# A change to a kernel

A Trainium2 kernel in raw Bass. Each change is traced through the code before it is run; then its result is given, and at the end why.

## The inputs

The reference program's inputs, by name, type and shape:

~~~text
L0_attn_x: float32 [4, 1024, 256]
L0_attn_norm_scale: float32 [256]
L0_attn_w_in: float32 [256, 1024]
L0_attn_conv_w: float32 [4, 1, 512]
L0_attn_conv_b: float32 [512]
L0_attn_A_log: float32 [512, 16]
L0_attn_D: float32 [512]
L0_attn_w_xproj: float32 [512, 48]
L0_attn_w_dt: float32 [16, 512]
L0_attn_b_dt: float32 [512]
L0_attn_w_out: float32 [512, 256]
L0_ffn_norm_weight: float32 [256]
L0_ffn_router_w: float32 [8, 256]
L0_ffn_sw1: float32 [256, 1024]
L0_ffn_sb1: float32 [1024]
L0_ffn_sw2: float32 [1024, 256]
L0_ffn_sb2: float32 [256]
L0_ffn_ew1: float32 [8, 256, 1024]
L0_ffn_eb1: float32 [8, 1024]
L0_ffn_ew2: float32 [8, 1024, 256]
L0_ffn_eb2: float32 [8, 256]
~~~

## The kernel

This version passes the check below. Parts that the changes do not touch are left out, as marked.

~~~python
from contextlib import ExitStack
import concourse.bass as bass
from concourse import mybir
ALU = mybir.AluOpType
ACT = mybir.ActivationFunctionType
F32 = mybir.dt.float32
I32 = mybir.dt.int32
U32 = mybir.dt.uint32
AX_X = mybir.AxisListType.X
ds = bass.ds
P = 128
TC = 512
NSUB = TC // P
class Chain:
    def __init__(self, eng, sem):
        self.eng, self.sem, self.before, self.n = eng, sem, 0, 0
    def start(self, before):
        self.before, self.n = before, 0
    def done(self, instruction):
        instruction.then_inc(self.sem, 1)
        self.n += 1
        return self
    def wait(self):
        self.eng.wait_ge(self.sem, self.before + self.n)
def build(nc, x, norm_scale, w_in, conv_w, conv_b, A_log, D_skip, w_xproj, w_dt, b_dt, w_out,
          norm_weight, router_w, sw1, sb1, sw2, sb2, ew1, eb1, ew2, eb2, out):
    NB, L, D = x.shape
    T = NB * L
    NT = T // TC
    HALVES = L // TC
    NSUBS = T // P
    DI = w_in.shape[1] // 2
    CH = DI // P
    N = A_log.shape[1]
    R = w_dt.shape[0]
    K = conv_w.shape[0]
    DC = D // P
    E, H = eb1.shape
    HC = H // P
    O = ew2.shape[2]
    TOPK = 2
    MC = 2 * CH
    NR = 4
    GJ = P // NR
    NF = N * GJ // P
    NG = N // NF
    NQ = CH * NF
# ... lines 48 to 56 left out
    acc_dram = nc.dram_tensor("acc_dram", [T, O], F32).ap()
# ... lines 58 to 74 left out
    with ExitStack() as whole:
        def sem(name):
            return whole.enter_context(nc.semaphore(name))
        def alloc(ctx):
            return lambda name, shape, dt=F32: ctx.enter_context(nc.sbuf_tensor(name, shape, dt))
        sb = alloc(whole)
        big = sb("big", [P, E * HC * O])
        assert 2 * 2 * NR * TC + 4 * NR * TC == E * HC * O == NT * TOPK * NSUB * D and NSUBS * D == 2 * 2 * NR * TC
        ident = sb("ident", [P, P])
        vecs = sb("vecs", [P, NV])
# ... lines 85 to 89 left out
        w_out_s = sb("w_out_s", [P, CH, D])
# ... lines 91 to 93 left out
        hT2 = sb("hT2", [P, 2, 2, 2 * P])
# ... lines 95 to 99 left out
        SE = NSUB * E
# ... lines 101 to 114 left out
        spread = sb("spread", [P, 3, 2, NSUB])
        nbias = sb("nbias", [P, 2, 2, NSUB])
        less_half = sb("less_half", [P, NSUBS])
# ... lines 118 to 123 left out
        psH = whole.enter_context(nc.psum_tensor("psH", [P, NR, TC], F32))
        psA = whole.enter_context(nc.psum_tensor("psA", [P, 2, TC], F32))
        psP = whole.enter_context(nc.psum_tensor("psP", [P, 2, TC], F32))
        psY, psS = psA[:, 0, :], psA[:, 1, :]
        def vec(name, i=0):
            a = vec_at[name] + i
            return vecs[:, a:a + 1]
        half = E * HC * O // 2
        rep = big[:, 0:half].rearrange("p (a w r t) -> p a w r t", a=2, w=2, r=NR)
        NX = 4
# ... lines 134 to 143 stand in the diff
        sb = alloc(stage1)
        xnT = sb("xnT", [P, DC, TC])
        w_in_s = sb("w_in_s", [P, DC, 2 * DI])
        w_xp_s = sb("w_xp_s", [P, CH, R + 2 * N])
        w_dt_s = sb("w_dt_s", [R, DI])
        convd = sb("convd", [P, K * CH, P])
        skipd = sb("skipd", [P, CH, P])
        gsum = sb("gsum", [P, GJ])
        A_q = sb("A_q", [P, CH, NR, NF])
        carry = sb("carry", [P, CH * NF, NR])
        rstd1 = sb("rstd1", [P, NSUBS])
        xr = sb("xr", [P, NSUB, D])
        xraw = sb("xraw", [P, 2, TC + K - 1])
        halo_s = sb("halo_s", [P, CH, K - 1])
        no_halo = sb("no_halo", [P, K - 1])
        xs = sb("xs", [P, 2, CH, TC])
        spe = sb("spe", [P, 2, TC])
        spr = sb("spr", [P, 2, TC])
        ud = sb("ud", [P, 2, 2, TC])
        proj = sb("proj", [R + 2 * N, TC])
        B4 = sb("B4", [P, NF, TC])
# ... lines 165 to 183 left out
        mvf = sb("mvf", [P, NT, NSUB, 2])
        scf = sb("scf", [P, NT, 4, NSUB])
        stage3.close()
# ... lines 187 to 193 stand in the diff
        s_ms = sem("s_ms")
        s_halo0 = sem("s_halo0")
        s_gsum = sem("s_gsum")
        s_diag = sem("s_diag")
        s_bn = sem("s_bn")
        s_neg = sem("s_neg")
        s_ssq = sem("s_ssq")
        s_half = sem("s_half")
        s_rstd = sem("s_rstd")
        s_xs0 = sem("s_xs0")
        s_first = sem("s_first")
        s_u0 = sem("s_u0")
# ... lines 206 to 209 left out
        halo_ready = sem("halo_ready")
        bcw_done = sem("bcw_done")
        b_here = [sem(f"b_here{i}") for i in range(NF)]
        c_here = [sem(f"c_here{i}") for i in range(NF)]
        xs_ready = sem("xs_ready")
        res_ready = sem("res_ready")
        sp_act = sem("sp_act")
        sp_pool = sem("sp_pool")
        u_ready = sem("u_ready")
        ud_out = [sem(f"ud_out{i}") for i in range(2)]
        rep_here = [sem(f"rep_here{i}") for i in range(2)]
        bx_ready = sem("bx_ready")
        dA_ready = sem("dA_ready")
# ... lines 223 to 229 left out
        s_rw = sem("s_rw")
# ... lines 231 to 233 left out
        rwT_full = sem("rwT_full")
        rwT_ready = sem("rwT_ready")
# ... lines 236 to 278 left out
        PE_STEPS = {0: ([("D", 2, 0)], [("D", 3, 0), ("I", 7, 0)]),
# ... lines 280 to 285 left out
                    7: ([("N", 6, -2)], [("C", 3, 1)]),
                    8: ([("N", 7, -2)], [("X", 0, 1)]),
                    9: ([("D", 0, 1)], [("D", 1, 1), ("R", 0, -1), ("R", 1, -1)]),
                    10: ([], [("L", 0, -1), ("U", 0, -1)]),
                    11: ([("U", 1, -1)], [("I", 4, 1)]),
                    12: ([("U", 2, -1)], [("N", 0, -1)]),
# ... lines 292 to 299 stand in the diff
                [(use, i, NT - 1) for use, i in [("U", 0), ("U", 1), ("N", 0), ("P", 0)]] +
                [(use, i + d, NT - 1) for i in range(1, 7) for use, d in (("U", 1), ("N", 0))] + [("N", 7, NT - 1)])
        def pe_step(k, n):
            parts = tuple([(use, i, k + d) for use, i, d in part if 0 <= k + d < NT] for part in PE_STEPS[n])
            if k == 0 and n == 0:
                parts = (parts[0], [("D", 3, 0), ("I", CH, 0), ("I", CH + 1, 0)])
# ... lines 306 to 323 left out
        def evacuated(eng, k, *uses):
            for use in uses:
                eng.wait_ge(p_free[bank_of(k, use)], PLACE[k, use] // 2 + 1)
# ... lines 327 to 330 left out
        def settled(eng):
            eng.sem_inc(s_passed, 1)
        def after(eng, sem, count):
            if not isinstance(count, int) or count > 0:
                eng.wait_ge(sem, count)
        def stage1_over(eng):
            for i in range(2):
                eng.wait_ge(p_free[i], (USES + 1 - i) // 2)
# ... lines 339 to 345 stand in the diff
        UPS = 2 * PAIRS
        SCATTERS = 16 * TOPK * NSUB
        @block.gpsimd
        def _(pool):
            nc.gpsimd.memset(ident[:], 0.0).then_inc(s_const, 1)
# ... lines 351 to 368 left out
            def input_chunk(k, c):
                g, j = k * CH + c, c % 2
                pool.wait_ge(sp_act, 6 * (g // 2) + 6)
                evacuated(pool, k, ("D", c))
                nc.gpsimd.tensor_tensor(spe[:, j], spe[:, j], ud[:, j, 0], ALU.subtract).then_inc(sp_pool, 1)
                nc.gpsimd.tensor_tensor(spr[:, j], spr[:, j], ud[:, j, 1], ALU.add).then_inc(sp_pool, 1)
                pool.wait_ge(sp_pool, 3 * g + 2)
                nc.gpsimd.tensor_tensor(ud[:, j, 0], spr[:, j], spe[:, j], ALU.add).then_inc(sp_pool, 1)
                pool.wait_ge(sp_pool, 3 * g + 3)
                pool.wait_ge(xs_ready, k + 1)
                nc.gpsimd.tensor_tensor(ud[:, j, 1], ud[:, j, 0], xs[:, k % 2, c], ALU.mult).then_inc(u_ready, 1)
            def input_step(k, q):
# ... lines 381 to 387 stand in the diff
                    pool.wait_ge(y_acc, summed(Q - NX))
                nc.gpsimd.tensor_tensor(X[:, Q % NX], rep[:, g % 2, 1],
                                        B4[:, f:f + 1, :].broadcast_to([P, NR, TC]),
                                        ALU.mult).then_inc(bx_ready, 1)
            link = Chain(pool, p_link)
            def roots(k):
                pool.wait_ge(v_ready, k + 1)
                nc.gpsimd.tensor_scalar(spread[:, 0, 1], mv[:, :, 1], 1e-5, None, ALU.add)
                link.done(nc.gpsimd.tensor_scalar(spread[:, 1, 1], mv[:, :, 1], 1e-5, 1e-8, ALU.add, ALU.mult)).wait()
                link.done(nc.gpsimd.tensor_tensor(spread[:, 0, 0], spread[:, 1, 1], mv[:, :, 1], ALU.add)).wait()
                link.done(nc.gpsimd.tensor_tensor(spread[:, 2], spread[:, 0],
                                                  less_half[:, 0:2 * NSUB].rearrange("p (a s) -> p a s", a=2),
                                                  ALU.pow)).wait()
# ... lines 401 to 438 left out
            nc.gpsimd.memset(less_half[:], -0.5).then_inc(s_half, 1)
            nc.gpsimd.memset(less_one[:], -1.0).then_inc(s_half, 1)
            pool.wait_ge(s_half, 2)
            pool.wait_ge(s_ms, 1)
# ... lines 443 to 457 stand in the diff
                        place(k - 2)
                    if k >= 2 and q in SCATTER_AT:
# ... lines 460 to 488 left out
            for k in range(NT):
                pool.wait_ge(con_here[k], TOPK * 16)
                nc.gpsimd.tensor_tensor(con[:, k, 0], con[:, k, 0], con[:, k, 1], ALU.add).then_inc(both_ready, 1)
        @block.sync
# ... lines 493 to 509 stand in the diff
            def load_b(k, f):
                sp.wait_ge(bcw_done, 16 * (k + 1))
                after(sp, bx_ready, (k - 1) * NQ + NQ - NF + f + 1)
                for i in range(NG):
                    row = i * NF + f
                    sp.dma_start(B4[i * GJ:(i + 1) * GJ, f, :],
                                 bc_dram[k % 2][row:row + 1, :].broadcast_to([GJ, TC])).then_inc(b_here[f], 16)
            def load_c(k, f):
                sp.wait_ge(bcw_done, 16 * (k + 1))
                if k:
                    sp.wait_ge(hc_ready, products(k * NQ - NF + f, NR - 1))
                for i in range(NG):
                    row = N + i * NF + f
                    sp.dma_start(C4[i * GJ:(i + 1) * GJ, f, :],
                                 bc_dram[k % 2][row:row + 1, :].broadcast_to([GJ, TC])).then_inc(c_here[f], 16)
            def store_ud(k, c):
                sp.wait_ge(u_ready, k * CH + c + 1)
# ... lines 527 to 533 stand in the diff
                for i in range(NG):
                    sp.dma_start(rep[i * GJ:(i + 1) * GJ, g % 2], src).then_inc(rep_here[g % 2], 16)
            def rows_of(k):
                return x_rows[:, k * NSUB:(k + 1) * NSUB, :]
            def load_xr(k):
                pwait(sp, k - 1, ("T", DC - 1))
                sp.dma_start(xr[:], rows_of(k)).then_inc(xr_here, 16)
            def load_x(k):
# ... lines 542 to 544 left out
                sp.dma_start(xrow[:, k % 2, :, 0:D], rows_of(k)).then_inc(x_here[k % 2], 16)
            def store_acc(k, h):
                sp.wait_ge(acc_done, 4 * k + 2 * h + 2)
                to = acc_dram[k * TC + h * 2 * P:k * TC + (h + 1) * 2 * P, :]
# ... lines 549 to 564 stand in the diff
            for k in range(NT):
                if k:
                    load_rep(k, 1)
# ... lines 568 to 658 left out
        def _(act):
            act.wait_ge(s_x, 16)
            for t in range(NSUB):
                nc.scalar.activation(junk1, x0[:, t, :], ACT.Square,
                                     accum_out=rstd1[:, t:t + 1]).then_inc(s_ssq, 1)
                act.wait_ge(s_ssq, t + 1)
            act.wait_ge(s_vecT, 1)
            nc.scalar.activation(vecs[:], psP[:, 0, 0:NV], ACT.Copy).then_inc(s_vecs, 1)
            act.wait_ge(s_vecs, 1)
            def read(k, use, out_, func, rows=P, **kw):
                src = pwait(act, k, use)[0:rows, :]
# ... lines 670 to 676 stand in the diff
                if s == NSUB - 1:
                    ins.then_inc(xr_ready, 1)
            def read_rows(k, d):
                read(k, ("T", d), xnT[:, d, :], ACT.Copy, scale=vec("norm_scale", d))
            def read_in(k, m):
                if m >= CH:
                    read(k, ("I", m), res[:, k % 2, m - CH, :], ACT.Copy)
                    return
# ... lines 685 to 691 stand in the diff
                else:
                    act.wait_ge(halo_ready, (k - 1) * 2 * CH + 2 * m + 2)
                nc.scalar.activation(xraw[:, m % 2, 0:K - 1], halo_s[:, m, :] if half else no_halo[:],
                                     ACT.Copy).then_inc(halo_ready, 1)
                read(k, ("I", m), xraw[:, m % 2, K - 1:], ACT.Copy)
                evacuated(act, k, ("I", m))
                nc.scalar.activation(halo_s[:, m, :], xraw[:, m % 2, TC:TC + K - 1], ACT.Copy).then_inc(halo_ready, 1)
            def read_conv(k, c):
                if c == 0 and k >= 2:
                    act.wait_ge(u_ready, (k - 1) * CH)
                    act.wait_ge(y_acc, (k - 1) * NQ)
                read(k, ("C", c), xs[:, k % 2, c, :], ACT.Identity, bias=vec("conv_b", c))
            def log_and_exp():
                act.preload_act_table_set("natural_log_exp_and_others")
# ... lines 706 to 713 left out
            def read_proj(k):
                if k:
                    act.wait_ge(bcw_done, 16 * k)
                read(k, ("X", 0), proj[:], ACT.Copy, rows=R + 2 * N)
            def dt_abs(k, c):
                g, j = k * CH + c, c % 2
                after(act, u_ready, g - 1)
                src = pwait(act, k, ("D", c))
                nc.scalar.activation(spe[:, j], src, ACT.Abs, bias=vec("b_dt", c)).then_inc(sp_act, 1)
            def dt_relu(k, c):
                read(k, ("D", c), spr[:, c % 2], ACT.Relu, bias=vec("b_dt", c))
            def dt_exp(k, h):
                act.wait_ge(sp_act, 6 * (2 * k + h) + 2)
                nc.scalar.activation(spe[:], spe[:], ACT.Exp, scale=-1.0).then_inc(sp_act, 1)
# ... lines 728 to 734 stand in the diff
            def dt_less_one(k, h):
                act.wait_ge(sp_act, 6 * (2 * k + h) + 5)
                nc.scalar.activation(ud[:, :, 0], ud[:, :, 0], ACT.Copy, bias=-1.0).then_inc(sp_act, 1)
            def dt_in(k, c):
                dt_abs(k, c)
                dt_relu(k, c)
            def normalize(k, i):
# ... lines 742 to 744 left out
                for s in range(2 * i, 2 * i + 2):
                    row = xrow[:, k % 2, s, 0:D]
                    ins = nc.scalar.activation(row, row, ACT.Identity, scale=spread[:, 2, 0, s:s + 1],
                                               bias=nbias[:, k % 2, 0, s:s + 1])
# ... lines 749 to 751 left out
            def read_logits(k):
                src = pwait(act, k, ("L", 0))[:, 0:SE]
# ... lines 754 to 757 left out
            def read_slots(k):
                src = pwait(act, k, ("P", 0))[:, 0:SE + E]
                nc.scalar.activation(pk[:, 2 * SE:], src, ACT.Copy).then_inc(p_free[bank_of(k, ("P", 0))], 1)
            def relu_up(k, i):
                src = pwait(act, k, ("U", i))
                after(act, o_done, k * UPS + i - 1)
                for m in range(2):
                    ins = nc.scalar.activation(hT2[:, i % 2, m, :], src[:, m * 2 * P:(m + 1) * 2 * P], ACT.Relu,
                                               bias=vec("sb1", (i % PER_HALF) * 2 + m))
# ... lines 767 to 798 left out
            def keep_state(Q, r):
                k, q = Q // NQ, Q % NQ
                if Q >= 0 and k % HALVES == 0:
                    last = psH[:, r, TC - 1:TC]
                    nc.scalar.activation(carry[:, q, r:r + 1], last, ACT.Copy).then_inc(carry_done, 1)
                    act.wait_ge(carry_done, (k // HALVES) * NQ * NR + q * NR + r + 1)
            def decay(k, q, r):
# ... lines 806 to 812 stand in the diff
                nc.scalar.activation(psH[:, r, :], rep[:, g % 2, 0, r, :], ACT.Exp,
# ... lines 814 to 853 stand in the diff
            relu_up(NT - 2, 6)
            relu_up(NT - 2, 7)
            normalize(NT - 1, 0)
# ... lines 857 to 866 left out
            def scale_rows(i, par):
                act.wait_ge(T_done, i + 1)
                for d in range(DC):
                    ins = nc.scalar.activation(nTb[:, par, d, :], psP[:, 0, d * P:(d + 1) * P], ACT.Copy,
                                               scale=vec("norm_weight", d))
# ... lines 872 to 900 left out
            def finish4(k):
                act.wait_ge(nb4_ready, k + 1)
                for s in range(NSUB):
                    row = xall[:, k * NSUB + s, :]
                    ins = nc.scalar.activation(row, row, ACT.Identity, scale=scf[:, k, 2, s:s + 1],
                                               bias=scf[:, k, 3, s:s + 1])
# ... lines 907 to 912 left out
        @block.vector
        def _(dve):
# ... lines 915 to 957 stand in the diff
                dve.wait_ge(dA_ready, Q * NR + r + 1)
                start = carry[:, q, r:r + 1] if k % HALVES else 0.0
                nc.vector.tensor_tensor_scan(psH[:, r, :], psH[:, r, :], X[:, Q % NX, r, :], start,
                                             ALU.mult, ALU.add).then_inc(scan_done, 1)
            def output_step(Q, r):
                f = Q % NF
                if Q % NQ < NF:
                    dve.wait_ge(c_here[f], 64 * (Q // NQ + 1))
                dve.wait_ge(scan_done, Q * NR + r + 1)
                nc.vector.tensor_tensor(X[:, Q % NX, r, :], psH[:, r, :], C4[:, f, :],
                                        ALU.mult).then_inc(hc_ready, 1)
# ... lines 969 to 974 left out
            link = Chain(dve, d_link)
            def residual(k, j):
                src = pwait(dve, k, ("O", j)).rearrange("p (s d) -> p s d", s=2)
# ... lines 978 to 1004 left out
            def add_rows(k, h, i):
# ... lines 1006 to 1009 left out
                nc.vector.scalar_tensor_tensor(out=ob[:, i, :], in0=xrow[:, k % 2, s, 0:D], scalar=nbias[:, k % 2, 1, s:s + 1],
                                               in1=psS[:, i * O:(i + 1) * O], op0=ALU.mult,
                                               op1=ALU.add).then_inc(acc_done, 1)
# ... lines 1013 to 1018 left out
            def parts(k, at):
                for part, d, *which in DVE_STEPS.get(at, []):
                    if 0 <= k + d < NT:
# ... lines 1022 to 1034 stand in the diff
                add_rows(NT - 2, 0, i)
            gate(NT - 1, CH - 1)
            for j in range(2):
# ... lines 1038 to 1072 left out
            def add_b1(i, par):
                e = dve.value_load(block_exp[0:1, ds(i, 1)], min_val=0, max_val=E - 1)
                for a in range(2):
                    dve.wait_ge(A_done, i * 2 + (a + 1))
                    bias = vecs[:, ds(e * HC + (vec_at["eb1"] + a * (HC // 2)), HC // 2)]
# ... lines 1078 to 1148 left out
        def _(pe):
            pe.wait_ge(s_const, 2)
            pe.wait_ge(s_vec, 16 * len(vec_parts))
            nc.tensor.transpose(psP[0:P, 0, 0:NV], vrows[0:NV, :], ident[0:NV, 0:NV]).then_inc(s_vecT, 1)
# ... lines 1153 to 1157 left out
            def transposes(k, d):
                pe.wait_ge(xr_ready, k + 1)
                dst = fill(k, ("T", d))
                for s in range(NSUB):
                    ins = nc.tensor.transpose(dst[:, s * P:(s + 1) * P], xr[:, s, d * P:(d + 1) * P], ident[:])
                ins.then_inc(p_full, 1)
            def in_proj(k, m):
# ... lines 1165 to 1172 stand in the diff
                ins.then_inc(p_full, 1)
            def conv(k, c):
# ... lines 1175 to 1190 stand in the diff
                    ins = nc.tensor.matmul(dst[0:R + 2 * N, :], w_xp_s[:, c, :], xs[:, k % 2, c, :],
                                           start=(c == 0), stop=(c == CH - 1))
                ins.then_inc(p_full, 1)
            def dt_proj(k, c):
                dst = fill(k, ("D", c))
# ... lines 1196 to 1198 left out
            def rows_up(k, d):
                dst = fill(k, ("R", d))
# ... lines 1201 to 1204 left out
            def router(k, _):
                dst = fill(k, ("L", 0))
# ... lines 1207 to 1214 left out
            def positions(k, _):
                dst = fill(k, ("P", 0))
# ... lines 1217 to 1228 left out
            def up(k, i):
                dst = fill(k, ("U", i))
# ... lines 1231 to 1239 left out
            def down(k, i):
# ... lines 1241 to 1248 left out
                for j in range(2):
                    for t in range(2):
                        ins = nc.tensor.matmul(psS[:, t * O:(t + 1) * O], hT2[:, i % 2, j, t * P:(t + 1) * P],
                                               sw2_s[:, 2 * p + j, :], start=False,
                                               stop=(p == PER_HALF - 1 and j == 1), skip_group_check=True)
                ins.then_inc(o_done, 1)
# ... lines 1255 to 1260 stand in the diff
            def add_state(Q):
                g, f = Q // NF, Q % NF
                if f == 0:
                    skip(g // CH, g % CH)
                for r in range(NR):
                    pe.wait_ge(hc_ready, products(Q, r))
                    ins = nc.tensor.matmul(psY[r * GJ:(r + 1) * GJ, :], gsum[:], X[:, Q % NX, r, :],
                                           start=False, stop=(f == NF - 1), skip_group_check=True)
                ins.then_inc(y_acc, 1)
# ... lines 1270 to 1275 stand in the diff
                    for c in range(CH):
                        ins = nc.tensor.matmul(dst[:, i * D:(i + 1) * D], res[:, k % 2, c, s * P:(s + 1) * P],
                                               w_out_s[:, c, :], start=(c == 0), stop=(c == CH - 1))
                ins.then_inc(p_full, 1)
            WORK = {"T": transposes, "I": in_proj, "C": conv, "X": x_proj, "D": dt_proj, "O": out_proj,
                    "R": rows_up, "L": router, "P": positions, "U": up, "N": down}
# ... lines 1282 to 1293 stand in the diff
                    first, rest = pe_step(k, n)
                    Q = k * NQ + n
                    work(first)
                    if k < NT or (k == NT and n == 0):
                        if Q:
# ... lines 1299 to 1368 left out
~~~

## The check

Each version is built for the chip and then run in the instruction-level simulator with its race detector on. The run must end, and the outputs must be finite and agree with the reference within bounds. A version can fail by a data race, a semaphore race, a deadlock, NaN or inf, wrong values, a read of memory that it has not written, or a refusal by the build. The simulator fills memory that was never written with NaN and refuses most reads of bytes that still belong to an earlier tile.

## Change 1, to the kernel above

~~~diff
--- before.py
+++ after.py
@@ -134,10 +134,14 @@
         X = big[:, half:].rearrange("p (n r t) -> p n r t", n=NX, r=NR)
         x0 = big[:, 0:half].rearrange("p (t d) -> p t d", d=D)
         vrows = X[:, 0, 0, 0:P]
-        st1 = X[:, 1, 0, 0:NSUBS * 6].rearrange("p (t s) -> p t s", s=6)
-        mv1 = X[:, 1, 1, 0:NSUBS * 2].rearrange("p (t s) -> p t s", s=2)
+        st1 = hT2[:, 0, 0, 0:NSUBS * 6].rearrange("p (t s) -> p t s", s=6)
+        mv1 = hT2[:, 0, 1, 0:NSUBS * 2].rearrange("p (t s) -> p t s", s=2)
         junk1 = X[:, 2, 0, 0:D]
-        rw = X[0:E, 3, 0, 0:D]
+        rw = X[0:E, 1, 2, 0:D]
+        pickr = X[:, 1, 3, :].rearrange("p (r m) -> p r m", r=NR)
+        xraw0 = big[:, half + (2 * NR + 1) * TC:half + (2 * NR + 1) * TC + CH * (TC + 8)].rearrange(
+            "p (c t) -> p c t", c=CH)
+        MIX = CH - 1
         ew2_s = big[:].rearrange("p (e c o) -> p e c o", e=E, c=HC)
         con = big[:].rearrange("p (k j s d) -> p k j s d", k=NT, j=TOPK, s=NSUB)
         stage1 = ExitStack()
@@ -187,7 +191,17 @@
         s_const = sem("s_const")
         s_x = sem("s_x")
         s_xr = sem("s_xr")
+        s_win = sem("s_win")
         s_w1 = sem("s_w1")
+        s_wx = sem("s_wx")
+        s_wout = sem("s_wout")
+        s_xr2 = sem("s_xr2")
+        s_x0read = sem("s_x0read")
+        s_mixed = sem("s_mixed")
+        s_diag2 = sem("s_diag2")
+        s_spread = sem("s_spread")
+        s_rep0 = sem("s_rep0")
+        s_prod0 = sem("s_prod0")
         s_vecT = sem("s_vecT")
         s_vecs = sem("s_vecs")
         s_vec = sem("s_vec")
@@ -292,8 +306,7 @@
                     13: ([("N", 1, -1)], [("U", 3, -1), ("I", 5, 1)]),
                     14: ([("N", 2, -1)], [("U", 4, -1), ("I", 6, 1)]),
                     15: ([("U", 5, -1)], [("N", 3, -1), ("P", 0, -1)])}
-        PE_FIRST = [("T", 0), ("T", 1), ("I", 0), ("I", 1), ("C", 0), ("I", 2), ("C", 1), ("I", 3), ("C", 2), ("C", 3),
-                    ("X", 0), ("D", 0), ("D", 1)]
+        PE_FIRST = [("T", 0), ("T", 1), ("I", 0), ("I", 1), ("I", 2), ("I", 3), ("C", MIX), ("X", 0), ("D", 0), ("D", 1)]
         LAST = ([("O", 0, NT - 1), ("O", 1, NT - 1)] +
                 [(use, i, NT - 2) for use, i in [("N", 4), ("U", 6), ("N", 5), ("U", 7)]] +
                 [("R", 0, NT - 1), ("R", 1, NT - 1), ("L", 0, NT - 1), ("N", 6, NT - 2), ("N", 7, NT - 2)] +
@@ -339,7 +352,11 @@
         def stage3_over(eng):
             for i in range(2):
                 eng.wait_ge(eo_out[i], 16 * ((NBLK + 1 - i) // 2))
-        W1_DMAS = 4
+        SPREADS = [(0, 0), (1, 0), (0, 1), (1, 1), (0, 2), (0, 3), (1, 2), (1, 3)]
+        COPIES = [(0, 0), (0, 1), (1, 0), (0, 2), (1, 1), (0, 3), (1, 2), (1, 3)]
+        MID = 2 * NR * TC * 2 // (2 * D)
+        FIRST_ROWS = 11
+        LAST_ROWS = 4
         SETUP2 = 8
         PAIRS = HC // 2
         PER_HALF = PAIRS
@@ -381,7 +398,9 @@
                 c, f = q // NF, q % NF
                 g, Q = k * CH + c, k * NQ + q
                 if f == 0:
-                    pool.wait_ge(rep_here[g % 2], 64 * (g // 2 + 1))
+                    pool.wait_ge(rep_here[g % 2], 64 * ((g + 1) // 2))
+                if Q == 1:
+                    pool.wait_ge(s_rep0, 2 * NR)
                 if c == 0:
                     pool.wait_ge(b_here[f], 64 * (k + 1))
                 if Q >= NX:
@@ -443,15 +462,26 @@
             nc.gpsimd.tensor_tensor(rstd1[:, 0:NSUB], rstd1[:, 0:NSUB], less_half[:, 0:NSUB],
                                     ALU.pow).then_inc(s_rstd, 1)
             pool.wait_ge(s_ms, 2)
-            nc.gpsimd.tensor_tensor(rstd1[:, NSUB:], rstd1[:, NSUB:], less_half[:, NSUB:],
+            nc.gpsimd.tensor_tensor(rstd1[:, NSUB:MID], rstd1[:, NSUB:MID], less_half[:, NSUB:MID],
                                     ALU.pow).then_inc(s_rstd, 1)
+            pool.wait_ge(s_first, 4)
+            link.done(nc.gpsimd.tensor_scalar(ud[:, 1, 0], spe[:, 1], 1.0, None, ALU.add)).wait()
+            link.done(nc.gpsimd.tensor_scalar(ud[:, 1, 0], ud[:, 1, 0], 1.0, None, ALU.subtract)).wait()
             pool.wait_ge(u_ready, 1)
             pool.sem_inc(sp_pool, 3)
             input_chunk(0, 1)
             pool.wait_ge(rwT_full, 1)
             for k in range(NT):
                 for q in range(NQ):
-                    input_step(k, q)
+                    if k or q:
+                        input_step(k, q)
+                    if k == 0 and q == 1:
+                        pool.wait_ge(s_prod0, NR)
+                        pool.sem_inc(bx_ready, 1)
+                    if k == 0 and q == 9:
+                        pool.wait_ge(s_ms, 3)
+                        nc.gpsimd.tensor_tensor(rstd1[:, MID:], rstd1[:, MID:], less_half[:, MID:],
+                                                ALU.pow).then_inc(s_rstd, 1)
                     if q in (4, 6):
                         input_chunk(k, q // 2)
                     if k >= 2 and q == 3:
@@ -493,17 +523,19 @@
         def _(sp):
             x_rows = xt.rearrange("(t p) d -> p t d", p=P)
             sp.dma_start(x0[:, 0:NSUB, :], x_rows[:, 0:NSUB, :]).then_inc(s_x, 16)
+            w_in_rows = w_in.rearrange("(c p) n -> p c n", p=P)
+            sp.dma_start(w_in_s[:, :, 0:DI], w_in_rows[:, :, 0:DI]).then_inc(s_win, 16)
             for name, src, n in vec_parts:
                 sp.dma_start(vrows[vec_at[name]:vec_at[name] + n, :], src).then_inc(s_vec, 16)
-            sp.dma_start(w_in_s[:], w_in.rearrange("(c p) n -> p c n", p=P)).then_inc(s_w1, 16)
-            sp.dma_start(w_xp_s[:], w_xproj.rearrange("(c p) n -> p c n", p=P)).then_inc(s_w1, 16)
-            sp.dma_start(w_dt_s[:], w_dt).then_inc(s_w1, 16)
-            sp.dma_start(w_out_s[:], w_out.rearrange("(c p) n -> p c n", p=P)).then_inc(s_w1, 16)
+            sp.dma_start(x0[:, NSUB:MID, :], x_rows[:, NSUB:MID, :]).then_inc(s_xr, 16)
+            sp.dma_start(w_xp_s[:], w_xproj.rearrange("(c p) n -> p c n", p=P)).then_inc(s_wx, 16)
+            sp.dma_start(w_dt_s[:], w_dt).then_inc(s_wx, 16)
+            sp.dma_start(rw, router_w).then_inc(s_rw, 16)
+            sp.dma_start(x0[:, MID:, :], x_rows[:, MID:, :]).then_inc(s_xr2, 16)
             a_rows = A_log.rearrange("(m j) (i f) -> i j m f", j=GJ, f=NF)
             for i in range(NG):
                 sp.dma_start(A_q[i * GJ:(i + 1) * GJ].rearrange("j c r f -> j (c r) f"), a_rows[i]).then_inc(s_A, 16)
-            sp.dma_start(x0[:, NSUB:, :], x_rows[:, NSUB:, :]).then_inc(s_xr, 16)
-            sp.dma_start(rw, router_w).then_inc(s_rw, 16)
+            sp.dma_start(w_in_s[:, :, DI:], w_in_rows[:, :, DI:]).then_inc(s_w1, 16)
             def store_bc(k):
                 evacuated(sp, k, ("X", 0))
                 sp.dma_start(bc_dram[k % 2], proj[R:R + 2 * N, :]).then_inc(bcw_done, 16)
@@ -527,7 +559,7 @@
                 sp.dma_start(ud_dram[k % 2, c], ud[:, c % 2]).then_inc(ud_out[c % 2], 16)
             def load_rep(k, c):
                 g = k * CH + c
-                sp.wait_ge(ud_out[c % 2], 16 * (g // 2 + 1))
+                sp.wait_ge(ud_out[c % 2], 16 * ((g + 1) // 2))
                 after(sp, bx_ready, (g - 2) * NF + NF)
                 after(sp, dA_ready, ((g - 2) * NF + NF) * NR)
                 src = ud_dram[k % 2, c].rearrange("(r j) w t -> j w r t", j=GJ)
@@ -549,16 +581,18 @@
                 sp.dma_start(to.rearrange("(s p) d -> p s d", p=P), ob[:]).then_inc(acc_out, 16)
             load_xr(1)
             store_bc(0)
-            for f in range(NF):
-                load_b(0, f)
-            store_ud(0, 0)
-            sp.wait_ge(s_bn, NSUBS - NSUB)
-            load_rep(0, 0)
+            load_b(0, 0)
             load_c(0, 0)
+            load_b(0, 1)
+            load_c(0, 1)
             store_ud(0, 1)
-            for f in range(1, NF):
-                load_c(0, f)
+            load_b(0, 2)
+            sp.wait_ge(s_x0read, 1)
             load_rep(0, 1)
+            load_c(0, 2)
+            load_b(0, 3)
+            load_c(0, 3)
+            sp.dma_start(w_out_s[:], w_out.rearrange("(c p) n -> p c n", p=P)).then_inc(s_wout, 16)
             sp.dma_start(sw1_s[:], sw1.rearrange("(c p) n -> p c n", p=P)).then_inc(s_w2, 16)
             sp.dma_start(sw2_s[:], sw2.rearrange("(c p) n -> p c n", p=P)).then_inc(s_w2, 16)
             sp.dma_start(sb2_s[:], sb2.rearrange("(a n) -> a n", a=1)).then_inc(s_w2, 16)
@@ -670,7 +704,7 @@
                 nc.scalar.activation(out_, src, func, **kw).then_inc(p_free[bank_of(k, use)], 1)
             def norm_row(k, s):
                 if s == 0:
-                    act.wait_ge(s_rstd, 2)
+                    act.wait_ge(s_rstd, 2 if (k + 1) * NSUB <= MID else 3)
                     act.wait_ge(xr_here, 16 * k)
                 at = k * NSUB + s
                 ins = nc.scalar.activation(xr[:, s, :], xr[:, s, :], ACT.Copy, scale=rstd1[:, at:at + 1])
@@ -685,7 +719,7 @@
                 half = k % HALVES
                 if m >= 2:
                     pwait(act, k, ("C", m - 2))
-                elif k:
+                elif k > 1:
                     pwait(act, k - 1, ("C", m + 2))
                 if half == 0:
                     act.wait_ge(s_halo0, 1)
@@ -728,7 +762,7 @@
             def dt_ln(k, h):
                 act.wait_ge(sp_act, 6 * (2 * k + h) + 3)
                 for j in range(2):
-                    after(act, ud_out[j], 16 * (2 * k + h))
+                    after(act, ud_out[j], 16 * (2 * k + h - 1 + j))
                 nc.scalar.activation(ud[:, :, 1], spe[:], ACT.Ln, bias=1.0).then_inc(sp_act, 1)
             def dt_one_plus(k, h):
                 nc.scalar.activation(ud[:, :, 0], spe[:], ACT.Copy, bias=1.0).then_inc(sp_act, 1)
@@ -806,7 +840,9 @@
                 c, f = q // NF, q % NF
                 g, Q = k * CH + c, k * NQ + q
                 if f == 0 and r == 0:
-                    act.wait_ge(rep_here[g % 2], 64 * (g // 2 + 1))
+                    act.wait_ge(rep_here[g % 2], 64 * ((g + 1) // 2))
+                if Q == 1 and r == 0:
+                    act.wait_ge(s_rep0, 2 * NR)
                 if Q:
                     act.wait_ge(hc_ready, products(Q - 1, r))
                 keep_state(Q - 1, r)
@@ -814,40 +850,73 @@
                                      scale=A_q[:, c, r, f:f + 1]).then_inc(dA_ready, 1)
             for d in range(DC):
                 read_rows(0, d)
+            nc.scalar.activation(junk1[:, 0:1], vecs[:, 0:1], ACT.Silu)
+            def read_first(m):
+                read(0, ("I", m), xraw0[:, m, K - 1:K - 1 + TC], ACT.Copy)
+                evacuated(act, 0, ("I", m))
+                nc.scalar.activation(halo_s[:, m, :], xraw0[:, m, TC:TC + K - 1], ACT.Copy).then_inc(halo_ready, 2)
+            def conv_weights(c):
+                for j in range(K):
+                    nc.scalar.activation(convd[:, j * CH + c, :], ident[:], ACT.Copy,
+                                         scale=vec("conv_w", j * CH + c)).then_inc(s_diag2, 1)
+            def silu_first(c):
+                if c == MIX:
+                    evacuated(act, 0, ("C", MIX))
+                else:
+                    act.wait_ge(s_mixed, K * (c + 1))
+                nc.scalar.activation(xs[:, 0, c], xs[:, 0, c], ACT.Silu).then_inc(s_xs0 if c < CH - 1 else xs_ready, 1)
+            read_first(0)
+            conv_weights(0)
+            read_first(1)
+            silu_first(0)
+            read_first(2)
+            conv_weights(1)
+            read_first(3)
+            silu_first(1)
+            conv_weights(2)
+            silu_first(2)
+            read_conv(0, MIX)
+            silu_first(MIX)
+            log_and_exp()
             act.wait_ge(s_A, 16 * NG)
             nc.scalar.activation(A_q[:], A_q[:], ACT.Exp).then_inc(s_neg, 1)
-            read_in(0, 0)
-            read_in(0, 1)
-            for c in range(CH):
-                read_conv(0, c)
-                if c + 2 < CH:
-                    read_in(0, c + 2)
-                evacuated(act, 0, ("C", c))
-                nc.scalar.activation(xs[:, 0, c], xs[:, 0, c], ACT.Silu).then_inc(s_xs0 if c < CH - 1 else xs_ready, 1)
-            log_and_exp()
-            read_proj(0)
-            dt_in(0, 0)
-            dt_in(0, 1)
-            dt_exp(0, 0)
-            act.wait_ge(sp_act, 3)
-            nc.scalar.activation(ud[:, 0, 1], spe[:, 0], ACT.Ln, bias=1.0).then_inc(s_first, 1)
-            nc.scalar.activation(ud[:, 0, 0], spe[:, 0], ACT.Copy, bias=1.0).then_inc(s_first, 1)
-            act.wait_ge(s_first, 2)
-            nc.scalar.activation(ud[:, 0, 0], ud[:, 0, 0], ACT.Copy, bias=-1.0).then_inc(s_first, 1)
-            nc.scalar.activation(ud[:, 1, 1], spe[:, 1], ACT.Ln, bias=1.0).then_inc(sp_act, 1)
-            nc.scalar.activation(ud[:, 1, 0], spe[:, 1], ACT.Copy, bias=1.0).then_inc(sp_act, 1)
-            act.wait_ge(sp_act, 5)
-            nc.scalar.activation(ud[:, 1, 0], ud[:, 1, 0], ACT.Copy, bias=-1.0).then_inc(sp_act, 1)
             act.wait_ge(rwT_full, 1)
             nc.scalar.activation(rwT[:], psS[:, 0:DC * E].rearrange("p (c e) -> p c e", c=DC),
                                  ACT.Copy).then_inc(rwT_ready, 1)
+            read_proj(0)
+            dt_abs(0, 0)
+            act.wait_ge(sp_act, 1)
+            nc.scalar.activation(spe[:, 0], spe[:, 0], ACT.Exp, scale=-1.0).then_inc(s_first, 1)
+            act.wait_ge(s_first, 1)
+            nc.scalar.activation(ud[:, 0, 1], spe[:, 0], ACT.Ln, bias=1.0).then_inc(s_first, 1)
+            dt_relu(0, 0)
+            dt_abs(0, 1)
+            act.wait_ge(sp_act, 2)
+            nc.scalar.activation(spe[:, 1], spe[:, 1], ACT.Exp, scale=-1.0).then_inc(s_first, 1)
+            act.wait_ge(s_first, 3)
+            nc.scalar.activation(ud[:, 1, 1], spe[:, 1], ACT.Ln, bias=1.0).then_inc(s_first, 1)
+            dt_relu(0, 1)
+            act.sem_inc(sp_act, 4)
+            def first_copy(w, r):
+                act.wait_ge(s_spread, SPREADS.index((w, r)) + 1)
+                if w == 0:
+                    if r == 0:
+                        act.wait_ge(s_neg, 2)
+                    nc.scalar.activation(rep[:, 0, 0, r, :], psH[:, r, :], ACT.Copy).then_inc(s_rep0, 1)
+                    nc.scalar.activation(psH[:, r, :], psH[:, r, :], ACT.Exp,
+                                         scale=A_q[:, 0, r, 0:1]).then_inc(dA_ready, 1)
+                else:
+                    act.wait_ge(s_prod0, r + 1)
+                    nc.scalar.activation(rep[:, 0, 1, r, :], psA[:, r % 2, :], ACT.Copy).then_inc(s_rep0, 1)
+            for w, r in COPIES:
+                first_copy(w, r)
             for s in range(NSUB):
                 norm_row(1, s)
-            act.wait_ge(s_neg, 2)
             for k in range(NT):
                 for q in range(NQ):
                     for r in range(NR):
-                        decay(k, q, r)
+                        if k or q:
+                            decay(k, q, r)
                         parts(k, (q, r))
             relu_up(NT - 2, 5)
             read_slots(NT - 2)
@@ -915,43 +984,81 @@
             dve.wait_ge(s_ssq, NSUB)
             nc.vector.tensor_scalar(rstd1[:, 0:NSUB], rstd1[:, 0:NSUB], 1.0 / D, 1e-5, ALU.mult, ALU.add).then_inc(s_ms, 1)
             nc.vector.memset(no_halo[:], 0.0).then_inc(s_halo0, 1)
+            nc.vector.memset(xraw0[:, :, 0:K - 1], 0.0).then_inc(s_halo0, 1)
             dve.wait_ge(s_const, 2)
             nc.vector.tensor_reduce(gsum[:], ident[:].rearrange("p (i j) -> p j i", j=GJ), AX_X, ALU.add).then_inc(s_gsum, 1)
+            nc.vector.tensor_copy(pickr.rearrange("p r (i j) -> p r i j", i=NG),
+                                  ident[:].rearrange("p (r j) -> p r j", j=GJ).unsqueeze(2).broadcast_to(
+                                      [P, NR, NG, GJ])).then_inc(s_gsum, 1)
             dve.wait_ge(s_rstd, 1)
             for s in range(NSUB):
                 ins = nc.vector.tensor_scalar(xr[:, s, :], x0[:, s, :], rstd1[:, s:s + 1], None, ALU.mult)
             ins.then_inc(xr_ready, 1)
             dve.wait_ge(s_vecs, 1)
-            for i in range(K * CH):
+            for j in range(K):
+                i = j * CH + MIX
                 nc.vector.tensor_scalar(convd[:, i, :], ident[:], vec("conv_w", i), None, ALU.mult).then_inc(s_diag, 1)
             for c in range(CH):
                 nc.vector.tensor_scalar(skipd[:, c, :], ident[:], vec("D", c), None, ALU.mult).then_inc(s_diag, 1)
+            def row_stats(first, end):
+                for t in range(first, end):
+                    ins = nc.vector.bn_stats(out=st1[:, t, :], in_=x0[:, t, :])
+                return ins
+            bn = Chain(dve, s_bn)
+            def mean_squares(first, end):
+                later = rstd1[:, first:end]
+                bn.wait()
+                for t in range(first, end):
+                    ins = nc.vector.bn_aggr(out=mv1[:, t, :], in_=st1[:, t, :])
+                bn.done(ins).wait()
+                bn.done(nc.vector.tensor_tensor(later, mv1[:, first:end, 0], mv1[:, first:end, 0], ALU.mult)).wait()
+                bn.done(nc.vector.tensor_tensor(later, later, mv1[:, first:end, 1], ALU.add)).wait()
+                nc.vector.tensor_scalar(later, later, 1e-5, None, ALU.add).then_inc(s_ms, 1)
+            def mix(c):
+                evacuated(dve, 0, ("I", c))
+                to = xs[:, 0, c, :]
+                nc.vector.tensor_scalar(to, xraw0[:, c, 0:TC], vec("conv_w", c), vec("conv_b", c), ALU.mult,
+                                        ALU.add).then_inc(s_mixed, 1)
+                for j in range(1, K):
+                    dve.wait_ge(s_mixed, K * c + j)
+                    nc.vector.scalar_tensor_tensor(out=to, in0=xraw0[:, c, j:j + TC], scalar=vec("conv_w", j * CH + c),
+                                                   in1=to, op0=ALU.mult, op1=ALU.add).then_inc(s_mixed, 1)
             dve.wait_ge(s_xr, 16)
-            for t in range(NSUB, NSUBS):
-                nc.vector.bn_stats(out=st1[:, t, :], in_=x0[:, t, :]).then_inc(s_bn, 1)
-            dve.wait_ge(s_bn, NSUBS - NSUB)
-            for t in range(NSUB, NSUBS):
-                nc.vector.bn_aggr(out=mv1[:, t, :], in_=st1[:, t, :]).then_inc(s_bn, 1)
-            later = rstd1[:, NSUB:]
-            dve.wait_ge(s_bn, 2 * (NSUBS - NSUB))
-            nc.vector.tensor_tensor(later, mv1[:, NSUB:, 0], mv1[:, NSUB:, 0], ALU.mult).then_inc(s_bn, 1)
-            dve.wait_ge(s_bn, 2 * (NSUBS - NSUB) + 1)
-            nc.vector.tensor_tensor(later, later, mv1[:, NSUB:, 1], ALU.add).then_inc(s_bn, 1)
-            dve.wait_ge(s_bn, 2 * (NSUBS - NSUB) + 2)
-            nc.vector.tensor_scalar(later, later, 1e-5, None, ALU.add).then_inc(s_ms, 1)
+            bn.done(row_stats(NSUB, FIRST_ROWS))
+            dve.wait_ge(s_halo0, 2)
+            for c in range(MIX):
+                mix(c)
+            bn.done(row_stats(FIRST_ROWS, MID))
+            mean_squares(NSUB, MID)
+            dve.wait_ge(s_xr2, 16)
+            bn.done(row_stats(MID, NSUBS - LAST_ROWS))
             dve.wait_ge(s_neg, 1)
             nc.vector.tensor_scalar(A_q[:], A_q[:], -1.0, None, ALU.mult).then_inc(s_neg, 1)
-            dve.wait_ge(s_first, 3)
-            nc.vector.tensor_tensor(spe[:, 0], spe[:, 0], ud[:, 0, 0], ALU.subtract).then_inc(s_u0, 1)
+            dve.wait_ge(s_first, 1)
+            nc.vector.tensor_scalar(ud[:, 0, 0], spe[:, 0], 1.0, None, ALU.add).then_inc(s_u0, 1)
+            dve.wait_ge(s_u0, 1)
+            dve.wait_ge(s_first, 2)
+            nc.vector.scalar_tensor_tensor(out=spe[:, 0], in0=ud[:, 0, 0], scalar=1.0, in1=spe[:, 0], op0=ALU.subtract,
+                                           op1=ALU.subtract).then_inc(s_u0, 1)
+            evacuated(dve, 0, ("D", 0))
             nc.vector.tensor_tensor(spr[:, 0], spr[:, 0], ud[:, 0, 1], ALU.add).then_inc(s_u0, 1)
-            dve.wait_ge(s_u0, 2)
-            nc.vector.tensor_tensor(ud[:, 0, 0], spr[:, 0], spe[:, 0], ALU.add).then_inc(s_u0, 1)
             dve.wait_ge(s_u0, 3)
+            nc.vector.tensor_tensor(ud[:, 0, 0], spr[:, 0], spe[:, 0], ALU.subtract).then_inc(s_u0, 1)
+            dve.wait_ge(s_u0, 4)
             dve.wait_ge(xs_ready, 1)
             nc.vector.tensor_tensor(ud[:, 0, 1], ud[:, 0, 0], xs[:, 0, 0], ALU.mult).then_inc(u_ready, 1)
+            last_row = row_stats(NSUBS - LAST_ROWS, NSUBS)
+            last_row.then_inc(s_x0read, 1)
+            def first_product(r):
+                dve.wait_ge(s_spread, SPREADS.index((1, r)) + 1)
+                if r == 0:
+                    dve.wait_ge(b_here[0], 64)
+                nc.vector.tensor_tensor(X[:, 0, r, :], psA[:, r % 2, :], B4[:, 0, :], ALU.mult).then_inc(s_prod0, 1)
             def scan(k, q, r):
                 Q = k * NQ + q
-                if r == 0:
+                if Q == 0:
+                    dve.wait_ge(s_prod0, r + 1)
+                elif r == 0:
                     dve.wait_ge(bx_ready, Q + 1)
                     if k % HALVES:
                         dve.wait_ge(carry_done, (k // HALVES) * NQ * NR + (q + 1) * NR)
@@ -1022,13 +1129,24 @@
                         part(k + d, *which)
             for k in range(NT):
                 for q in range(NQ):
+                    if k == 0 and q == 0:
+                        first_product(0)
                     scan(k, q, 0)
                     if k or q:
                         output_step(k * NQ + q - 1, 3)
+                    if k == 0 and q == 1:
+                        dve.wait_ge(s_x0read, 1)
+                        mean_squares(MID, NSUBS)
                     parts(k, (q, 0))
                     for r in range(1, NR):
+                        if k == 0 and q == 0 and r == 1:
+                            first_product(1)
                         scan(k, q, r)
+                        if k == 0 and q == 0 and r == 1:
+                            first_product(2)
                         output_step(k * NQ + q, r - 1)
+                        if k == 0 and q == 0 and r == 1:
+                            first_product(3)
                         parts(k, (q, r))
             output_step(NT * NQ - 1, 3)
             for i in range(2):
@@ -1165,8 +1283,8 @@
                 dst = fill(k, ("I", m))
                 if m == 0:
                     evacuated(pe, k, ("T", 0), ("T", 1))
-                    if k == 0:
-                        pe.wait_ge(s_w1, 16 * W1_DMAS)
+                if k == 0 and m % CH == 0:
+                    pe.wait_ge(s_w1 if m else s_win, 16)
                 for d in range(DC):
                     ins = nc.tensor.matmul(dst, w_in_s[:, d, m * P:(m + 1) * P], xnT[:, d, :],
                                            start=(d == 0), stop=(d == DC - 1))
@@ -1175,16 +1293,23 @@
                 dst = fill(k, ("C", c))
                 evacuated(pe, k, ("I", c))
                 if k == 0:
-                    pe.wait_ge(s_diag, K * CH + CH)
-                pe.wait_ge(halo_ready, k * 2 * CH + 2 * c + 1)
+                    pe.wait_ge(s_diag, K + CH)
+                    pe.wait_ge(s_halo0, 2)
+                else:
+                    if k == 1 and c == 0:
+                        pe.wait_ge(s_diag2, K * MIX)
+                    pe.wait_ge(halo_ready, k * 2 * CH + 2 * c + 1)
+                src = xraw[:, c % 2] if k else xraw0[:, c]
                 for j in range(K):
-                    ins = nc.tensor.matmul(dst, convd[:, j * CH + c, :], xraw[:, c % 2, j:j + TC],
+                    ins = nc.tensor.matmul(dst, convd[:, j * CH + c, :], src[:, j:j + TC],
                                            start=(j == 0), stop=(j == K - 1))
                 ins.then_inc(p_full, 1)
             def x_proj(k, _):
                 dst = fill(k, ("X", 0))
                 if k:
                     pe.wait_ge(xs_ready, k + 1)
+                else:
+                    pe.wait_ge(s_wx, 32)
                 for c in range(CH):
                     if k == 0:
                         pe.wait_ge(*((s_xs0, c + 1) if c < CH - 1 else (xs_ready, 1)))
@@ -1255,6 +1380,9 @@
             def skip(k, c):
                 g = k * CH + c
                 pe.wait_ge(xs_ready, k + 1)
+                if g == 0:
+                    pe.wait_ge(s_prod0, NR)
+                    pe.wait_ge(s_rep0, 2 * NR)
                 after(pe, z_done, g)
                 nc.tensor.matmul(psY, skipd[:, c, :], xs[:, k % 2, c, :], start=True, stop=False,
                                  skip_group_check=True)
@@ -1270,6 +1398,8 @@
             def out_proj(k, j):
                 if j == 0:
                     pe.wait_ge(z_done, (k + 1) * CH)
+                    if k == 0:
+                        pe.wait_ge(s_wout, 16)
                 dst = fill(k, ("O", j))
                 for i in range(2):
                     s = 2 * j + i
@@ -1282,12 +1412,25 @@
             def work(part):
                 for use, i, t in part:
                     WORK[use](t, i)
+            def spread(w, r):
+                if r == 0:
+                    pe.wait_ge(*((u_ready, 1) if w else (s_u0, 4)))
+                if w == 1 and r == 1:
+                    pe.wait_ge(rwT_ready, 1)
+                if w == 1 and r >= 2:
+                    pe.wait_ge(s_rep0, COPIES.index((1, r - 2)) + 1)
+                to = psA[:, r % 2, :] if w else psH[:, r, :]
+                nc.tensor.matmul(to, pickr[:, r, :], ud[:, 0, w, :], start=True, stop=True).then_inc(s_spread, 1)
             for use, i in PE_FIRST:
                 WORK[use](0, i)
-            pe.wait_ge(s_rw, 16)
-            for d in range(DC):
-                ins = nc.tensor.transpose(psS[:, d * E:(d + 1) * E], rw[:, d * P:(d + 1) * P], ident[0:E, 0:E])
-            ins.then_inc(rwT_full, 1)
+                if use == "C":
+                    pe.wait_ge(s_rw, 16)
+                    for d in range(DC):
+                        ins = nc.tensor.transpose(psS[:, d * E:(d + 1) * E], rw[:, d * P:(d + 1) * P], ident[0:E, 0:E])
+                    ins.then_inc(rwT_full, 1)
+            pe.wait_ge(s_gsum, 2)
+            for w, r in SPREADS:
+                spread(w, r)
             pe.wait_ge(s_gsum, 1)
             for k in range(NT + 2):
                 for n in range(NQ):
~~~

### Trace

1. The diff, in order.
- Views: `st1`, `mv1` move into `hT2`; `rw` moves to `X[0:E,1,2]`; `pickr` in `X[:,1,3]` and `xraw0` are new.
- New semaphores; `PE_FIRST` loses C0, C1, C2; `SPREADS`, `COPIES`, `MID` are new.
- Pool: `rep_here` thresholds, a skipped first `input_step`, `sem_inc(bx_ready)`, a third `rstd1` part, two `link` operations.
- SP: split loads, no store or load of chunk 0, a new order.
- ACT: `read_first`, `conv_weights`, `silu_first`, an open-coded first softplus, `first_copy`.
- DVE: `mix`, `row_stats`, `mean_squares`, `first_product`.
- PE: split weight waits, `src` in `conv`, `spread` into psH and psA.

2. Sizes. The assert gives big = 16384 and half = 8192. NSUBS·D = 8192 gives NT·D = 2048. DC = 2 (T0, T1 in `PE_FIRST`), so D = 256, NT = 8, NSUBS = 32. CH = 4, NQ = 16, NF = 4, NG = 4. MID = 8192/512 = 16, so x0 rows 0..15 are floats 0..4095, exactly `rep[:,0]`; rows 16..31 are `rep[:,1]`. `st1` needs 192 of 256 columns and `mv1` 64. Counted from half, `rw` is 3072..3327, `pickr` 3584..4095, `junk1` 4096..4351 and `xraw0` 4608..6687. They are disjoint, and all are clear of vrows.

3. Are the moved bytes overwritten early? X slot 1 is first written by the pool at Q=1. That is behind `pool.wait_ge(rwT_full, 1)` for `rw` and `s_rep0` 8 for `pickr`: copy 8 waits `s_prod0` 4, and that product waits `s_spread` 8. Slots 2 and 3 follow later. `xraw0` readers finish before xs_ready and the softplus. `hT2` is next written by `relu_up(0,0)`, from k=1; the second `mean_squares` runs in DVE's Q=1 and each link waits.

4. Placement. The order becomes T0 b0, T1 b1, I0 b0, I1 b1, I2 b0, I3 b1, C3 b0, X b1, D0 b0, D1 b1. Does any wait still name (0,C0..2)? `read_in` used `pwait(act, k-1, ("C", m+2))`, now only for k>1; k=1, m<2 finds xraw never used. `PLACE` itself is computed in left-out lines.

5. First convolution. The memset of `xraw0[:, :, 0:3]` gives s_halo0 = 2. `read_first(m)` writes columns 3..514 and copies 512..514 to halo_s after `evacuated`. halo_ready gains 2 each time, 8 in all, which equals k·2·CH for k=1. `mix(c)` waits I c and s_halo0 2, then s_mixed 4c+j between taps; Silu waits 4(c+1). It uses the tap offsets j:j+TC and weights j·CH+c of `conv`, with conv_b once. s_diag is 4+4 = 8, the wait `K + CH`; s_diag2 is 12 = K·MIX.
Cycle? ACT reads I0 and I1 before `silu_first(0)`; `mix(0)` needs only I0. `read_first(2)` frees `mix(2)`, and I3 is read before C3. There is no loop.
Is an engine increment of 2 legal? The Trainium skill's main page says compute semaphores increment by 1, while this `then_inc(halo_ready, 2)` sits on an activation. Whether the builder enforces that is not shown; it stays a risk.

6. Statistics. s_bn: rows 4..10 make 1, rows 11..15 make 2; `bn.wait()` is 2, then 3, 4, 5 with waits. Rows 16..27 make 6, and rows 28..31 raise s_x0read. The second call waits both. s_ms reaches 3 and the pool adds s_rstd 3. `norm_row` waits 2 for k ≤ 3 and 3 afterwards, matching columns 0..15 and 16..31.

7. First softplus. DVE: ud = e+1 (s_u0 1), spe = (ud−1)−e (2), spr += ln (3), ud = spr − spe (4). The sign agrees with the old e−(u−1) being added. `evacuated(dve, 0, ("D", 0))` covers the relu. The pool computes (e+1)−1 for chunk 1 after s_first 4, with link waits, then uses the old formula. sp_act: two abs plus `sem_inc` 4 = 6. That `sem_inc` does not await the Ln or relu, but the pool's s_first 4 and `evacuated` D1 do. The next dt_exp waits 8, consistent. `link` gains two counts; printed `roots` has no `start`, so it continues cumulatively; other link uses are left out.

8. Spread values. `pickr[p,r,i*32+j] = ident[p,r*32+j]`, so the product at row i·32+j is ud[r·32+j], the same mapping as `"(r j) w t -> j w r t"`. Operands are SBUF fp32 and each output is one full bank.

9. Handshakes. PE issues (0,0)1, (1,0)2, (0,1)3, (1,1)4, (0,2)5, (0,3)6, (1,2)7, (1,3)8. Spread (1,1) waits rwT_ready for psS. (1,2) waits s_rep0 3, which is copy (1,0); it waited s_prod0 1, so both readers of psA bank 0 are finished and never overlap. (1,3) waits s_rep0 5, copy (1,1).
DVE: product0, scan0, product1 (s_spread 4), scan1, product2 (7), output0, product3 (8). Scan0 needs dA_ready 1 from copy (0,0), which needs s_neg 2, raised before s_first is awaited. Copy (1,1) needs product1; nothing there waits on product3. Scan2 needs dA_ready 3 from copy (0,2), the fourth. No cycle appears; DVE `parts(0,(0,0))` has left-out contents.
Copy then Exp on psH[r] is read-then-write on ACT with no wait between. The Copy reads what the in-place Exp later replaces.
`skip` with g=0 waits s_prod0 4 and s_rep0 8 before psY is restarted.

10. Counts without chunk 0. rep_here: g=1 64, g=2 64, g=3 128. ud_out: g=1 16, g=2 16, g=3 32. `dt_ln` for pair 1: j=0 waits 0, j=1 waits 16. For j=0 the readers of ud[:,0] are the spreads, and ACT has already waited all eight. bx_ready: step 1 and `sem_inc` give 2 in either order, and scan Q=1 waits 2, so both are needed; step 3 gives 4, which `load_rep` g=2 wants. `load_b(1,f)` waits 13+f, the count after step 12+f.

11. SP order. `load_rep(0,1)` waits s_x0read, and DVE reaches that without B4, C4 or rep. `store_ud(0,1)` needs u_ready 2; the pool needs s_first, u_ready 1 and sp_act 6, among others. s_wx 32 takes the full total of two loads; s_win, s_w1 and s_wout have one DMA each. w_out_s is awaited in `out_proj` k=0, and the second half of w_in at m=4.

12. Weighing. No printed line leads to a failure. The riskiest new access is the reuse of psA bank 0 by spread (1,2), closed by `pe.wait_ge(s_rep0, COPIES.index((1, r - 2)) + 1)` together with `act.wait_ge(s_prod0, r + 1)`. Remaining risks are the increment of 2 and the unseen placement, DVE parts and link lines. The forecast is a pass.

Verdict before the run: it passes the check (chance of passing: 77 in 100).

### Result

The version passed the check. It also gave the right result on a Trainium2 chip.

## Why change 1 passed

A near version failed with a data race:

~~~text
PsumBankConflict: PSUM bank conflict (core 0): DVE READ(psA) and the earlier Activation READ(psA) both use PSUM bank 4, partitions 0-31, and nothing orders them: the earlier instruction is Activation instruction #47 and engine DVE is only synchronized with Activation instructions through #40.
Prior Instruction I-2578 : ACT Activation wait:S[s_spread]>=2 out=[dt.float32@big_set+2048:[[16384, 128], [1, 512]]] in=[dt.float32@psA_set:[[1024, 128], [1, 512]], 0, 1, 0] func=ActivationFunctionType.Copy  update:S[s_rep0]++1
[cut]
~~~

From that version to this one (the hunks that bear on the fault; 3 others are left out):

~~~diff
--- before.py
+++ after.py
@@ -353,4 +353,6 @@
             for i in range(2):
                 eng.wait_ge(eo_out[i], 16 * ((NBLK + 1 - i) // 2))
+        SPREADS = [(0, 0), (1, 0), (0, 1), (1, 1), (0, 2), (0, 3), (1, 2), (1, 3)]
+        COPIES = [(0, 0), (0, 1), (1, 0), (0, 2), (1, 1), (0, 3), (1, 2), (1, 3)]
         MID = 2 * NR * TC * 2 // (2 * D)
         FIRST_ROWS = 11
@@ -896,12 +898,19 @@
             dt_relu(0, 1)
             act.sem_inc(sp_act, 4)
-            def first_decay(r):
-                act.wait_ge(s_spread, 2 * r + 1)
-                if r == 0:
-                    act.wait_ge(s_neg, 2)
-                nc.scalar.activation(rep[:, 0, 0, r, :], psH[:, r, :], ACT.Copy).then_inc(s_rep0, 1)
-                nc.scalar.activation(psH[:, r, :], psH[:, r, :], ACT.Exp, scale=A_q[:, 0, r, 0:1]).then_inc(dA_ready, 1)
-                act.wait_ge(s_spread, 2 * r + 2)
-                nc.scalar.activation(rep[:, 0, 1, r, :], psA[:, r % 2, :], ACT.Copy).then_inc(s_rep0, 1)
+            def first_copy(w, r):
+                act.wait_ge(s_spread, SPREADS.index((w, r)) + 1)
+                if w == 0:
+                    if r == 0:
+                        act.wait_ge(s_neg, 2)
+                    nc.scalar.activation(rep[:, 0, 0, r, :], psH[:, r, :], ACT.Copy).then_inc(s_rep0, 1)
+                    nc.scalar.activation(psH[:, r, :], psH[:, r, :], ACT.Exp,
+                                         scale=A_q[:, 0, r, 0:1]).then_inc(dA_ready, 1)
+                else:
+                    act.wait_ge(s_prod0, r + 1)
+                    nc.scalar.activation(rep[:, 0, 1, r, :], psA[:, r % 2, :], ACT.Copy).then_inc(s_rep0, 1)
+            for w, r in COPIES:
+                first_copy(w, r)
+            for s in range(NSUB):
+                norm_row(1, s)
             for k in range(NT):
                 for q in range(NQ):
@@ -1047,5 +1051,5 @@
             last_row.then_inc(s_x0read, 1)
             def first_product(r):
-                dve.wait_ge(s_spread, 2 * r + 2)
+                dve.wait_ge(s_spread, SPREADS.index((1, r)) + 1)
                 if r == 0:
                     dve.wait_ge(b_here[0], 64)
@@ -1405,16 +1413,13 @@
                 for use, i, t in part:
                     WORK[use](t, i)
-            def spread_first(r):
+            def spread(w, r):
                 if r == 0:
-                    pe.wait_ge(s_gsum, 2)
-                    pe.wait_ge(s_u0, 4)
-                nc.tensor.matmul(psH[:, r, :], pickr[:, r, :], ud[:, 0, 0, :], start=True, stop=True).then_inc(s_spread, 1)
-                if r == 0:
-                    pe.wait_ge(u_ready, 1)
+                    pe.wait_ge(*((u_ready, 1) if w else (s_u0, 4)))
+                if w == 1 and r == 1:
                     pe.wait_ge(rwT_ready, 1)
-                if r >= 2:
-                    pe.wait_ge(s_prod0, r - 1)
-                    pe.wait_ge(s_rep0, 2 * r - 2)
-                nc.tensor.matmul(psA[:, r % 2, :], pickr[:, r, :], ud[:, 0, 1, :], start=True, stop=True).then_inc(s_spread, 1)
+                if w == 1 and r >= 2:
+                    pe.wait_ge(s_rep0, COPIES.index((1, r - 2)) + 1)
+                to = psA[:, r % 2, :] if w else psH[:, r, :]
+                nc.tensor.matmul(to, pickr[:, r, :], ud[:, 0, w, :], start=True, stop=True).then_inc(s_spread, 1)
             for use, i in PE_FIRST:
                 WORK[use](0, i)
~~~

The easiest place to break is psA, which holds each spread product in bank `r % 2` while two engines read it: DVE in `first_product(r)` and ACT in the copy to `rep[:, 0, 1, r, :]`. In this version the copy first executes `act.wait_ge(s_prod0, r + 1)`. It therefore starts only after the product on the same bank has completed. PE then refills a bank only after `pe.wait_ge(s_rep0, COPIES.index((1, r - 2)) + 1)`, which is 3 for (1,2) and 5 for (1,3).

The near version shows what the `s_prod0` wait prevents. Its `first_decay(0)` waited only for `2 * r + 2` = 2 on `s_spread`, and `first_product(0)` waited for the same 2. Both could then read psA at once. The printed ACT instruction has `wait:S[s_spread]>=2` and writes `big_set+2048`, which is `rep[:, 0, 0 + 1, 0]`, so it is that copy. The DVE instruction is not printed; it is likely `first_product(0)`.

The deciding rule is that two engines may not access one PSUM bank and quadrant unordered, reads against reads included. It comes from the message, and the Trainium skill's PSUM page agrees: it measured the ACT and DVE read pair colliding on 20 of 20 executes.

The trace in hindsight. The forecast was right. Step 9 decided it: copy (1,0) "waited s_prod0 1, so both readers of psA bank 0 are finished and never overlap", which is the ordering the near version lacked. Recounted, its values hold: spreads 1 to 8, products waiting 2, 4, 7 and 8, refills waiting 3 and 5. The pass settles step 5's doubt: the build accepts `then_inc(halo_ready, 2)`, and the chip run gave the right result. Step 4 rested on left-out placement, step 7 on left-out `link` uses, and step 9 on the contents of `parts`; the run showed no failure there.

To carry over. When a change lets two engines consume the same matmul result from one PSUM bank, check that one reader waits for the other's completion as well as for the matmul, since a shared producer wait does not order two reads.
